# A change to a kernel

A Trainium2 kernel in raw Bass. Each change is traced through the code before it is run; then its result is given, and at the end why.

## The inputs

The reference program's inputs, by name, type and shape:

~~~text
x: float32 [6250, 128]
src: int32 [100000]
dst: int32 [100000]
edge_attr_64: float32 [100000, 64]
edge_weight: float32 [100000]
L1_gnn_ln_g: float32 [128]
L1_gnn_ln_b: float32 [128]
L1_gnn_W_l: float32 [128, 128]
L1_gnn_b_l: float32 [128]
L1_gnn_W_r: float32 [128, 128]
L1_gnn_b_r: float32 [128]
L1_gnn_att: float32 [8, 16]
L1_gnn_bias: float32 [128]
L2_gnn_W1: float32 [320, 128]
L2_gnn_b1: float32 [128]
L2_gnn_W2: float32 [128, 128]
L2_gnn_b2: float32 [128]
L2_gnn_Wn: float32 [128, 128]
L2_gnn_bn: float32 [128]
L2_gnn_gamma: float32 [128]
L2_gnn_beta: float32 [128]
L3_gnn_w_self: float32 [128, 128]
L3_gnn_b_self: float32 [128]
L3_gnn_w_neigh: float32 [128, 128]
L3_gnn_b_neigh: float32 [128]
L3_gnn_w_id: float32 [128, 128]
L3_gnn_b_id: float32 [128]
L3_gnn_a_low: float32 [128, 1]
L3_gnn_ab_low: float32 [1]
L3_gnn_a_high: float32 [128, 1]
L3_gnn_ab_high: float32 [1]
L3_gnn_a_id: float32 [128, 1]
L3_gnn_ab_id: float32 [1]
~~~

## The kernel

This version passes the check below. Parts that the changes do not touch are left out, as marked.

~~~python
from contextlib import ExitStack
import concourse.bass as bass
from concourse import mybir
F32 = mybir.dt.float32
I32 = mybir.dt.int32
U32 = mybir.dt.uint32
U8 = mybir.dt.uint8
BF16 = mybir.dt.bfloat16
ALU = mybir.AluOpType
ACT = mybir.ActivationFunctionType
AX_X = mybir.AxisListType.X
NODES, EDGES, D, REL, HEADS = 6250, 100000, 128, 64, 8
P = 128
HC = D // HEADS
TQ = 4
NIT = 14
QB = 14
NQ = NIT * QB
NT = NQ * TQ
EPAD = NT * P
CH = 7
TP = NT // CH
NB = -(-NODES // P)
NPAD = NB * P
BT = 7
NBAT = NB // BT
QE = TQ * P
UNDER_WAY = 42
WRING = 7
RING = 2 * WRING
FILLS = WRING
# ... lines 32 to 34 left out
ROWW = D + 2 * HEADS
# ... lines 36 to 41 left out
EPS = 1e-5
LRANK, SLOT, WEIGHT, FIRST = range(4)
# ... lines 44 to 47 left out
ONEHOT_LEAD = 5
GATHER_QUADS = 4
PE_QUADS, DVE_QUADS, SP_QUADS = 4, 7, 4
# ... lines 51 to 54 left out
def gnn_program(nc, x, src_e, dst_t, prev_t, next_t, dst_e, last_row, weight_e, rel_t,
# ... lines 56 to 59 left out
    with ExitStack() as ctx:
        def sb(name, shape, dt=F32):
            return ctx.enter_context(nc.sbuf_tensor(name, shape, dt))
        def sem(name):
            return ctx.enter_context(nc.semaphore(name))
# ... lines 65 to 82 left out
        rec = sb("rec", [P, NT, 4])
# ... lines 84 to 90 left out
        quad_rank, block_rank = sb("quad_rank", [1, NQ], I32), sb("block_rank", [1, NB], I32)
        dlast = sb("dlast", [TP, CH])
        w_lr, w_ab = sb("w_lr", [P, 2 * D]), sb("w_ab", [P, 2 * D])
        biases, bias_parts = sb("biases", [3, 5 * D]), sb("bias_parts", [P, 5 * D], BF16)
        b_lr, b_u, b_n = biases[:, 0:2 * D], biases[:, 2 * D:3 * D], biases[:, 3 * D:5 * D]
        b_lr_parts, b_u_parts, b_n_parts = (bias_parts[:, f:t] for f, t in ((0, 2 * D), (2 * D, 3 * D), (3 * D, 5 * D)))
        ones_b, lnb3 = sb("ones_b", [P, P], BF16), sb("lnb3", [P, 3])
# ... lines 98 to 104 left out
        a_b, ab_b = sb("a_b", [P, 3 * D]), sb("ab_b", [P, 3])
        xa = sb("xa", [P, NB, D])
# ... lines 107 to 118 left out
        onehot = quads[:].rearrange("p r (t e) -> p r t e", e=P)
# ... lines 120 to 125 left out
        rows = nodes_ph[:, 2 * BT * P:4 * BT * P].rearrange("p (s r f) -> p s r f", s=2, f=D)
# ... lines 127 to 131 left out
        msg = sb("msg", [P, 2, TQ, ROWW])
# ... lines 133 to 142 left out
        nodes = sb("nodes", [P, 4 * BT, D])
        y7, x7, h7, ht7 = (nodes[:, k * BT:(k + 1) * BT, :] for k in range(4))
        nt7 = sb("nt7", [P, BT, D])
        out7 = sb("out7", [P, BT, 2 * D])
        tails = agg[0:TP]
        heads = out7[0:TP].rearrange("p b f -> p (b f)")[:, 0:CH * ROWW].rearrange("p (c f) -> p c f", f=ROWW)
        own = work[:, 0:NB * D].rearrange("p (j f) -> p j f", f=D)
# ... lines 150 to 155 stand in the diff
            s = q % RING
            of, s = (g, s) if s < WRING else (more[l], s - WRING)
            return of[:, s * TQ:(s + 1) * TQ, :]
        bst = sb("bst", [P, BT, 6])
        mv = sb("mv", [P, 2, BT, 2])
        var, std, rstd, nshift = (sb(n, [P, 2, BT]) for n in ("var", "std", "rstd", "nshift"))
# ... lines 162 to 167 stand in the diff
        nlr_s = sb("nlr_s", [NB, P], BF16)
        htot = sb("htot", [NB, 2])
# ... lines 170 to 177 left out
        def nview(buf, parts=P, dt=F32):
            v = buf[0:parts].rearrange("p b f -> p (b f)")
# ... lines 180 to 188 left out
        bank = []
# ... lines 190 to 200 left out
        tables_in, src_in, x_in, weights_in = (sem(n) for n in ("tables_in", "src_in", "x_in", "weights_in"))
        consts_made, zeros_made, zeroed = sem("consts_made"), sem("zeros_made"), sem("zeroed")
        prep_pe, prep_dve, rows_ready, rows_saved, rank0_in = (
            sem(n) for n in ("prep_pe", "prep_dve", "rows_ready", "rows_saved", "rank0_in"))
        pool_step, offs_ready = sem("pool_step"), sem("offs_ready")
        tables_kept, lrow_in = sem("tables_kept"), sem("lrow_in")
        block_in, nlr_in = ([sem(f"{n}{s}") for s in range(2)] for n in ("block_in", "nlr_in"))
        rdr_in, first_blocks = sem("rdr_in"), sem("first_blocks")
        pair_done, pair_read = sem("pair_done"), sem("pair_read")
        sel_ready, flips_done, rows_copied, sums_done, sums_read = (
            sem(n) for n in ("sel_ready", "flips_done", "rows_copied", "sums_done", "sums_read"))
        gathered = [sem(f"gathered{s}") for s in range(RING)]
        partial_done, partial_copied, banks_cleared = (sem(n) for n in ("partial_done", "partial_copied", "banks_cleared"))
        partial_stored = [sem(f"partial_stored{r}") for r in range(2)]
        onehot_ready, slots_equal, scan_ahead, bias_added = (
            sem(n) for n in ("onehot_ready", "slots_equal", "scan_ahead", "bias_added"))
        hist_ready, hist_done, hist_pe, hist_dve = (sem(n) for n in ("hist_ready", "hist_done", "hist_pe", "hist_dve"))
        loaded = {l: [sem(f"loaded{l}_{s}") for s in range(WRING)] for l in (1, 2)}
        expanded = {l: sem(f"expanded{l}") for l in (1, 2)}
        onehot_t_ready = {l: sem(f"onehot_t_ready{l}") for l in (1, 2)}
        slope_ready, leaky_ready, alpha_done, alpha_copied, scan_done, max_t_done = (
            sem(n) for n in ("slope_ready", "leaky_ready", "alpha_done", "alpha_copied", "scan_done", "max_t_done"))
        ex_ready, weighted = sem("ex_ready"), sem("weighted")
        hidden_ready, hidden_used, messages_ready = (sem(n) for n in ("hidden_ready", "hidden_used", "messages_ready"))
        tails_in, last_tails_in, heads_in, chain_pe, chain_dve, chain_act, chain_out = (
            sem(n) for n in ("tails_in", "last_tails_in", "heads_in", "chain_pe", "chain_dve", "chain_act", "chain_out"))
        node_rows, node_rows_read = [sem(f"node_rows{s}") for s in range(SUMS_RING)], sem("node_rows_read")
        var_ready, std_ready = sem("var_ready"), sem("std_ready")
        norm_ready, xt_done, xt_copied, z_done, node_out = (
            sem(n) for n in ("norm_ready", "xt_done", "xt_copied", "z_done", "node_out"))
        half_done, half_split = sem("half_done"), sem("half_split")
        first_states_kept = sem("first_states_kept")
        rel_cleared = sem("rel_cleared")
        rows_stored, rank_scattered = ([sem(f"{n}{s}") for s in range(2)] for n in ("rows_stored", "rank_scattered"))
        state_kept, state_stored = sem("state_kept"), sem("state_stored")
# ... lines 236 to 241 stand in the diff
        def sweep(stages, beside=None):
            most = max(lead for _, lead in stages)
            for i in range(-most, NQ):
                for stage, lead in stages:
                    if 0 <= i + lead < NQ:
                        stage(0, i + lead)
# ... lines 248 to 254 stand in the diff
        def is_batch(b, batch):
            return isinstance(b, int) and b == batch
# ... lines 257 to 265 left out
        def states(b):
            if isinstance(b, int):
                return xa[:, b * BT:(b + 1) * BT, :]
            return xa[:, bass.ds(b * BT, BT), :]
        def loaded_values(engine, table, first, count, top):
            _, values = nc.values_load_multi_w_load_instructions(
                table[0:1, first:first + count], engines=[engine], min_val=0, max_val=top,
                skip_runtime_bounds_check_because="a rank is at most the number of nodes")
            return values
# ... lines 275 to 291 left out
        def _(sp):
# ... lines 293 to 297 left out
            sp.dma_start(xa[:], x.rearrange("(j k) f -> k j f", k=P)).then_inc(x_in, 16)
# ... lines 299 to 328 left out
            sp.dma_start(part_d[0:ZROWS, :].rearrange("(p r) f -> p r f", p=P),
                         zeros[:, 0:ROWW].unsqueeze(1).broadcast_to([P, 7, ROWW])).then_inc(zeroed, 16)
            for to in (xr_d, b_d):
                sp.dma_start(to[0:XROWS, :].rearrange("(p r) f -> p r f", p=P),
                             zeros[:, 0:D].unsqueeze(1).broadcast_to([P, XROWS // P, D])).then_inc(zeroed, 16)
# ... lines 334 to 344 left out
            def load_blocks(at):
                b, layer = at % NBAT, (0, 2, 3)[at // NBAT]
                first = loaded_values(mybir.EngineType.SP, block_rank, b * BT, BT, NPAD)
                if b == 1:
                    sp.wait_ge(partial_copied, FILLS + (layer + 1) * NQ)
                if at >= 2:
                    sp.wait_ge(flips_done, at - 1)
                for r in range(BT):
                    sp.dma_start(wins[:, at % 2, r, :], acc[:, bass.ds(first[r], P)]).then_inc(block_in[at % 2], 16)
# ... lines 354 to 359 left out
            def load_windows(l, by_rank):
                held, by_rank = [], by_rank.bitcast(U8).rearrange("r e -> (r e)")
                def stage(n, q):
# ... lines 363 to 366 left out
                    for t in range(TQ):
                        first = held[i % SP_QUADS * TQ + t]
# ... lines 369 to 398 left out
            sp.wait_ge(out_stored, 16 + 16 * NBAT)
            sp.wait_ge(state_stored, 16 + 16 * NBAT)
            for r in range(2):
                sp.wait_ge(partial_stored[r], 16 + 16 * NQ // 2)
        @block.gpsimd
# ... lines 404 to 409 stand in the diff
            pool.memset(trieq[:], 1.0)
            pool.memset(hmask[:], 1.0)
# ... lines 412 to 430 left out
            def gather_quads(l, table):
                rows_used, before = ((partial_done, FILLS), (weighted, 2), (expanded[2], WRING), (partial_done, FILLS + 3 * NQ))[l]
# ... lines 433 to 435 left out
                for i in range(NQ):
                    if i % GATHER_QUADS == 0 and i + GATHER_QUADS > RING:
                        pool.wait_ge(rows_used, before + i + GATHER_QUADS - RING)
# ... lines 439 to 480 left out
            def select(layer, b):
# ... lines 482 to 484 left out
                if layer == 2:
                    if b == 0:
                        pool.wait_ge(partial_done, FILLS + 3 * NQ)
                    pool.tensor_scalar(sel[:, at % 2].rearrange("p r n -> p (r n)"), nlr[:, at % 2, :], iota_col[:, 0:1],
                                       None, ALU.is_equal).then_inc(sel_ready, 1)
# ... lines 490 to 524 left out
        def _(pe):
            def mm(to, lhsT, rhs, start=True, stop=True):
                return nc.tensor.matmul(to, lhsT, rhs, start=start, stop=stop, skip_group_check=True)
# ... lines 528 to 542 left out
            mm(bank[4][0:TP, CH:2 * CH], ones[0:TP, 0:TP], tsm[:, 0, :]).then_inc(prep_pe, 1)
# ... lines 544 to 549 left out
            last.then_inc(prep_pe, 1)
# ... lines 551 to 561 left out
            def sum_ranks(l, rows_of, rows_ready):
                held = []
                def stage(n, q):
# ... lines 565 to 571 left out
                    if i < len(PARTIAL_BANKS[l]):
                        pe.wait_ge(onehot_ready, at + 1)
# ... lines 574 to 585 left out
            def count(n, q):
# ... lines 587 to 617 left out
            def select_sums(at, base, bias_row=None):
# ... lines 619 to 621 left out
                for r in range(BT):
                    to = bank[base + r // 4][:, (r % 4) * D:(r % 4 + 1) * D]
                    last = mm(to, sel[:, at % 2, r, :], rows[:, at % 2, r, :], stop=bias_row is None)
                    if bias_row is not None:
                        last = mm(to, ones_b[:], bias_row, start=False)
                last.then_inc(sums_done, 1)
            def tables_on_pe(m, q):
                if not is_batch(m, NIT // 2 - 1):
# ... lines 630 to 636 stand in the diff
                if q == STEP_TABLES + 3:
                    pe.wait_ge(hist_dve, 2)
# ... lines 639 to 643 left out
            sweep([(sum_ranks(0, gathered_rows, None), 0), (count, COUNT_LEAD)], tables_on_pe)
# ... lines 645 to 705 left out
            def maxima_t(n, q):
# ... lines 707 to 710 left out
                mm(bank[2][:, 0:2 * TQ * HEADS], tops[:, r, :], less_top[:]).then_inc(max_t_done, 1)
# ... lines 712 to 761 left out
            def own_projections(b, q):
                if q == STEP_FLIP:
# ... lines 764 to 766 left out
                    to_columns(x7, D, 0).then_inc(xt_done, 1)
# ... lines 768 to 787 left out
            for b in range(NBAT):
# ... lines 789 to 791 left out
                pe.wait_ge(mix_copied, b + 1)
# ... lines 793 to 801 left out
        def _(act):
            act.sem_inc(partial_copied, FILLS)
            act.sem_inc(alpha_copied, 2)
            act.sem_inc(ex_ready, 2)
            act.sem_inc(hidden_ready, 2)
            act.sem_inc(mix_copied, 1)
# ... lines 808 to 828 left out
            def clear(l, i):
                nc.scalar.copy(partial_bank(l, i)[:, P:QE].rearrange("p (t e) -> p t e", e=P),
                               zeros[:, 0:P].unsqueeze(1).broadcast_to([P, TQ - 1, P])).then_inc(banks_cleared, 1)
# ... lines 832 to 854 left out
            def root(count, k=0):
                act.wait_ge(var_ready, count + 1)
                nc.scalar.activation(std[:, k], var[:, k], ACT.Sqrt).then_inc(std_ready, 1)
# ... lines 858 to 892 left out
            def apply_norm(of, to, k, count, done, free=None):
                act.wait_ge(scale_ready, count + 1)
                if free is not None:
                    act.wait_ge(free[0], free[1])
                for r in range(BT):
                    last = nc.scalar.activation(to[:, r, :], of[:, r, :], ACT.Identity, bias=nshift[:, k, r:r + 1],
                                                scale=rstd[:, k, r:r + 1])
                last.then_inc(done, 1)
# ... lines 901 to 905 left out
            def first_std(b):
                act.wait_ge(var_ready, b + 1)
                nc.scalar.activation(std[:], var[:], ACT.Sqrt).then_inc(std_ready, 1)
# ... lines 909 to 934 left out
                act.wait_ge(alpha_done, i + 3)
                nc.scalar.copy(alpha_t[:, r, :], bank[(3, 6)[r]][0:TQ * HEADS, 0:P]).then_inc(alpha_copied, 1)
# ... lines 937 to 944 stand in the diff
            nc.scalar.activation(cexp[:, 0], cexp[:, 0], ACT.Exp)
            nc.scalar.activation(cexp[:, 1], cexp[:, 1], ACT.Exp)
            nc.scalar.activation(cexp[:, 2], cexp[:, 2], ACT.Exp).then_inc(chain_act, 1)
            root(NBAT)
            columns_out(NBAT).then_inc(xt_copied, 1)
            for b in range(NBAT, 2 * NBAT):
                rows_out(b, (2, 3, 4, 5), a_d)
                if b + 1 < 2 * NBAT:
                    root(b + 1)
                    columns_out(b + 1).then_inc(xt_copied, 1)
            def hidden(n, q):
                i, r = n * QB + q, q % 2
                act.wait_ge(expanded[2], i + 1 + WRING)
                nc.scalar.activation(hid[:, r, :], bank[r][:, :], ACT.Relu, bias=b1c[:, 0:1]).then_inc(hidden_ready, 1)
# ... lines 959 to 963 left out
            def new_states(b):
# ... lines 965 to 967 left out
                act.dma_start(x3_d[b * BT * P:(b + 1) * BT * P, :].rearrange("(j k) f -> k j f", k=P),
                              x7[:]).then_inc(state_stored, 16)
                nc.scalar.copy(states(b), x7[:]).then_inc(state_kept, 1)
            copy_rows(NBAT)
            copy_rows(NBAT + 1)
            root(2 * NBAT)
            inner_norm(0)
            for b in range(1, NBAT - 1):
                root(2 * NBAT + 2 * b - 1)
                copy_rows(NBAT + b + 1)
                inner_norm(b)
                root(2 * NBAT + 2 * b, 1)
                new_states(b - 1)
            root(2 * NBAT + 2 * (NBAT - 1) - 1)
            inner_norm(NBAT - 1)
            root(2 * NBAT + 2 * (NBAT - 1), 1)
            new_states(NBAT - 2)
            root(2 * NBAT + 2 * NBAT - 1, 1)
            new_states(NBAT - 1)
# ... lines 987 to 995 stand in the diff
                return nc.scalar.activation(y7[:, 2 * k:2 * k + c, :], z[:, :, D:], ACT.Relu)
            def own_columns(b, q):
                if q == STEP_COLUMNS:
                    columns_out(2 * NBAT + b).then_inc(xt_copied, 1)
                if q == STEP_SPLIT:
                    act.wait_ge(half_done, b + 1)
                    act.wait_ge(mix_read, b + 1)
# ... lines 1003 to 1005 left out
                if q == STEP_SPLIT2:
# ... lines 1007 to 1010 left out
                    nc.scalar.activation(h7[:], y7[:], ACT.Square).then_inc(split_ready, 1)
                for k, at in enumerate((STEP_ROOT, STEP_EXP, STEP_EXP2)):
                    if q == at:
                        gate(z_id, k, 3 * b + k)
            clear_first(3)
            sweep([(clear_again(3), 0)], own_columns)
            def copy_rows_2(b):
                act.wait_ge(flips_done, 2 * NBAT + b + 1)
                act.wait_ge(sums_done, 2 * NBAT + b + 1)
                for k in range(4):
                    c = 2 if k < 3 else 1
                    last = nc.scalar.copy(rows_2[:, 2 * k:2 * k + c, :],
                                          bank[k][:, 0:c * 2 * D].rearrange("p (r f) -> p r f", f=2 * D))
# ... lines 1024 to 1061 stand in the diff
            v = nc.vector
            dve.sem_inc(leaky_ready, 2)
# ... lines 1064 to 1066 left out
            dve.sem_inc(mix_read, 1)
# ... lines 1068 to 1097 left out
            dve.wait_ge(prep_pe, 1)
# ... lines 1099 to 1129 left out
            dve.wait_ge(prep_pe, 2)
# ... lines 1131 to 1148 left out
            def of_tiles(table, width, i, field):
                return table[:, bass.ds(i * TQ, TQ), field].unsqueeze(2).broadcast_to([P, TQ, width])
            def every_tile(width, i, field, table=rec):
                return (iota_ps[:, 0:width].unsqueeze(1).broadcast_to([P, TQ, width]), of_tiles(table, width, i, field))
# ... lines 1153 to 1167 left out
            def equal_slots(l, lead):
                def stage(n, q):
                    i, to = n * QB + q, q % ONEHOT_RING[l]
                    sums_added(l, i - lead)
                    v.tensor_tensor(onehot[:, to], *every_tile(P, i, LRANK), ALU.is_equal).then_inc(onehot_ready, 1)
                return stage
# ... lines 1174 to 1182 stand in the diff
                v.tensor_tensor(onehot[:, to], *every_tile(P, i, SLOT), ALU.is_equal).then_inc(onehot_ready, 1)
            def hist_one_hots(n, q):
# ... lines 1185 to 1187 left out
                v.tensor_tensor(hilo1[:, to], iota_ps.unsqueeze(1).unsqueeze(1).broadcast_to(shape),
                                hilo[:, i * TQ:(i + 1) * TQ, :].unsqueeze(3).broadcast_to(shape),
                                ALU.is_equal).then_inc(hist_ready, 1)
            def transposed_one_hots(l, per_quad):
                def stage(n, q):
                    i, r, s = n * QB + q, q % 2, q % WRING
                    dve.wait_ge(loaded[l][s], 16 * per_quad * (uses(n, q, WRING) + 1))
                    v.tensor_scalar(onehot_t[:, r, :], lrb[:, s, :], iota_col[:, 0:1], None,
                                    ALU.is_equal).then_inc(onehot_t_ready[l], 1)
                return stage
            def norm_stats(of, k=0):
                for r in range(BT):
                    v.bn_stats(bst[:, r, :], of[:, r, :])
                dve.drain()
                for r in range(BT):
                    v.bn_aggr(mv[:, k, r, :], bst[:, r, :])
                dve.drain()
                v.tensor_scalar(var[:, k], mv[:, k, :, 1], EPS, None, ALU.add).then_inc(var_ready, 1)
            def norm_scale(count, k=0):
                r1 = rstd[:, k]
                dve.wait_ge(std_ready, count + 1)
# ... lines 1209 to 1216 left out
            def norm_shift(count, k=0):
                norm_scale(count, k)
                v.scalar_tensor_tensor(out=nshift[:, k], in0=mv[:, k, :, 0], scalar=-1.0, in1=rstd[:, k],
                                       op0=ALU.mult, op1=ALU.mult)
                dve.drain()
                dve.sem_inc(scale_ready, 1)
            def layer_norm(to, of, count):
                norm_stats(of)
                norm_scale(count)
                for r in range(BT):
                    v.tensor_scalar(to[:, r, :], of[:, r, :], mv[:, 0, r, 0:1], rstd[:, 0, r:r + 1], ALU.subtract, ALU.mult)
                dve.drain()
            def bc7(v2):
                return v2.unsqueeze(1).broadcast_to([P, BT, D])
            def tables(m, q):
                if not is_batch(m, NIT // 2 - 1):
                    return
                if q == STEP_WEIGHTS:
                    dve.wait_ge(weights_in, 16 * N_WEIGHTS)
                    v.tensor_copy(lnb3[:], lnb[:, 0:1].broadcast_to([P, 3])).then_inc(prep_dve, 1)
                high = nview(nt7, 3)[:, 0:5 * D]
# ... lines 1238 to 1244 stand in the diff
                    for t in range(TQ):
                        v.tensor_scalar(att_q[:, t, t * HEADS:(t + 1) * HEADS], hmask[:], attc[:, 0:1], None, ALU.mult)
# ... lines 1247 to 1316 left out
                if q == STEP_TABLES + 4:
# ... lines 1318 to 1320 left out
                    v.tensor_copy(block_rank[:], bank[2][0:1, P + 2 * NB:P + 3 * NB])
                    dve.drain()
                    dve.sem_inc(hist_dve, 1)
# ... lines 1324 to 1331 stand in the diff
                    last = v.tensor_copy(wins[:, at % 2, r, :], acc[:, bass.ds(first[r], P)])
                    if r in (3, BT - 1):
                        last.then_inc(first_blocks, 1)
            def select(at):
# ... lines 1336 to 1338 left out
                v.tensor_scalar(sel[:, at % 2].rearrange("p r n -> p (r n)"), nlr[:, at % 2, :], iota_col[:, 0:1],
                                None, ALU.is_equal).then_inc(sel_ready, 1)
            first_windows(0)
            select(0)
            select(1)
            for b in range(NBAT):
                y = (y7, x7)[b % 2]
# ... lines 1346 to 1362 left out
                v.tensor_scalar(var[:, 1], mv[:, 0, :, 1], 1.0 + EPS, EPS * EPS, ALU.mult, ALU.add).then_inc(var_ready, 1)
                dve.wait_ge(std_ready, b + 1)
# ... lines 1365 to 1374 left out
                v.scalar_tensor_tensor(out=nshift[:, 1], in0=mv[:, 0, :, 0], scalar=-1.0, in1=rstd[:, 1],
                                       op0=ALU.mult, op1=ALU.mult)
                dve.drain()
                dve.sem_inc(scale_ready, 1)
                if b + 2 < NBAT:
                    select(b + 2)
                for r in range(BT):
                    v.tensor_scalar(xa[:, b * BT + r, :], y[:, r, :], mv[:, 0, r, 0:1], rstd[:, 0, r:r + 1],
# ... lines 1383 to 1385 left out
            dve.wait_ge(pair_read, 4 * NBAT)
            v.tensor_copy(iota_ps, iota_row[:])
# ... lines 1388 to 1393 stand in the diff
            v.tensor_tensor(penc[:, 1, 0:NT - 1], lrow[0:HEADS, 1:], lrow[0:HEADS, 0:NT - 1], ALU.not_equal)
            for c2 in range(CH):
                for c in range(c2 + 1):
                    v.tensor_scalar(chain_m[:, c2 * (c2 + 1) // 2 + c, :], lrow[:, c2 * TP:(c2 + 1) * TP],
                                    dlast[:, c:c + 1], None, ALU.is_equal)
# ... lines 1399 to 1409 left out
            def run_maxima(n, q):
# ... lines 1411 to 1414 left out
                dve.wait_ge(scan_ahead, i + 1)
                v.tensor_tensor_scan(seg_max[:, r, ::-1], pen[:, s, 1, ::-1], fwd[:, ::-1],
# ... lines 1417 to 1427 stand in the diff
            sweep([(weigh, 1), (leaky, 4), (run_maxima, 3), (one_hots, 2), (transposed_one_hots(1, TQ + 2), 6)])
            tail_m, head_m = tails[:, :, D + HEADS:], heads[:, :, D + HEADS:]
# ... lines 1430 to 1440 left out
            top = bank[5][0:TP, 0:CH * HEADS].rearrange("p (c h) -> p c h", h=HEADS)
# ... lines 1442 to 1469 left out
            for b in range(NBAT):
# ... lines 1471 to 1476 left out
                v.tensor_tensor(y7[:].rearrange("p b (h c) -> p b h c", c=HC),
                                sums[:, :, 0:D].rearrange("p b (h c) -> p b h c", c=HC),
                                rden[:].unsqueeze(3).broadcast_to([P, BT, HEADS, HC]), ALU.mult).then_inc(node_rows_read, 1)
# ... lines 1480 to 1496 left out
            def messages(n, q):
# ... lines 1498 to 1500 left out
                v.tensor_tensor(to, bank[2 + r][:, :].rearrange("p (t f) -> p t f", f=D),
                                b2_b[:].unsqueeze(1).broadcast_to([P, TQ, D]), ALU.add).then_inc(bias_added, 1)
# ... lines 1503 to 1522 left out
            def residual(b):
                v.tensor_tensor(h7[:], h7[:], bc7(beta_b[:]), ALU.add)
                dve.drain()
                v.tensor_tensor(h7[:], h7[:], states(b), ALU.add)
                dve.drain()
                norm_stats(h7, 1)
            first_windows(1)
            updated(0)
            norm_shift(2 * NBAT)
            for b in range(1, NBAT):
                updated(b)
                scaled(b - 1)
                norm_shift(2 * NBAT + 2 * b - 1)
                residual(b - 1)
                norm_shift(2 * NBAT + 2 * b, 1)
# ... lines 1538 to 1642 stand in the diff
    from concourse.bass_utils import run_bass_kernel_spmd
    def flat(name, count, fill):
        a = np.asarray(inputs[name])
        return np.concatenate([a, np.full((count - a.shape[0],) + a.shape[1:], fill, a.dtype)])
# ... lines 1647 to 1649 left out
    arrays = {
        "x": flat("x", NPAD, 0),
# ... lines 1652 to 1674 left out
~~~

## The check

Each version is built for the chip and then run in the instruction-level simulator with its race detector on. The run must end, and the outputs must be finite and agree with the reference within bounds. A version can fail by a data race, a semaphore race, a deadlock, NaN or inf, wrong values, a read of memory that it has not written, or a refusal by the build. The simulator fills memory that was never written with NaN and refuses most reads of bytes that still belong to an earlier tile.

## Change 1, to the kernel above

~~~diff
--- before.py
+++ after.py
@@ -150,6 +150,8 @@
         mix = work[:, NB * D:NB * D + BT * 2 * D].rearrange("p (b f) -> p b f", f=2 * D)
         mix_a = work[:, NB * D + BT * 2 * D:NB * D + 2 * BT * 2 * D].rearrange("p (b f) -> p b f", f=2 * D)
         mix_sq = out7
+        mixes = (mix, nodes[:, 2 * BT:4 * BT, :].rearrange("p (b k) f -> p b (k f)", k=2))
+        sums_y = (y7, nt7)
         more = {0: nodes, 1: nodes, 2: nodes,
                 3: work[:, NB * D:NB * D + WRING * QE].rearrange("p (r f) -> p r f", f=D)}
         def quad_rows(l, q):
@@ -162,6 +164,7 @@
         nwt2 = sb("nwt2", [P, 2, BT])
         nwt = nwt2[:, 0]
         rden = sb("rden", [P, BT, HEADS])
+        gate_of, five = sb("gate_of", [P, 2, BT * 2]), sb("five", [P, 1])
         z_id, z_mix = sb("z_id", [P, 5, BT]), sb("z_mix", [P, 5, BT * 2])
         hist = sb("hist", [NB, 8, P])
         histi = sb("histi", [NB, 2, P], I32)
@@ -236,6 +239,8 @@
         scale_ready, centred, applied, split_ready = (sem(n) for n in ("scale_ready", "centred", "applied", "split_ready"))
         mix_copied, square_ready, mix_read, exp_wanted, exp_ready = (
             sem(n) for n in ("mix_copied", "square_ready", "mix_read", "exp_wanted", "exp_ready"))
+        gate_step, dot_step, row_step, norm_step, gates_done = (
+            sem(n) for n in ("gate_step", "dot_step", "row_step", "norm_step", "gates_done"))
         out_ready, out_stored = sem("out_ready"), sem("out_stored")
         def uses(n, q, ring):
             return (QB // ring) * n + q // ring
@@ -248,7 +253,7 @@
                 if beside is not None and i >= 0:
                     beside(i // (2 * QB), i % (2 * QB))
         (STEP_STATES, STEP_FLIP, STEP_COLUMNS, STEP_PROJECT, STEP_SPLIT, STEP_PROJECT2, STEP_SPLIT2, STEP_DOTS,
-         STEP_ROOT, STEP_SCORE, STEP_EXP, STEP_ELU, STEP_EXP2, STEP_MIX) = range(1, 29, 2)
+         STEP_ROOT, STEP_SCORE, STEP_EXP, STEP_ELU, STEP_EXP2, STEP_MIX) = range(0, 28, 2)
         STEP_WEIGHTS, STEP_TABLES = 2, 20
         assert NQ % GATHER_QUADS == NQ % PE_QUADS == NQ % DVE_QUADS == NQ % SP_QUADS == 0
         assert NIT // 2 == NBAT and STEP_TABLES + COUNT_LEAD >= 2 * QB and STEP_TABLES + 4 < 2 * QB
@@ -404,6 +409,7 @@
         def _(pool):
             pool.memset(ones[:], 1.0)
             pool.memset(ones_b[:], 1.0)
+            pool.memset(five[:], 5.0)
             pool.memset(bias_parts[:], 0.0)
             pool.memset(ident[:], 0.0)
             pool.memset(tri[:], 1.0)
@@ -630,7 +636,7 @@
                     return
                 if q == STEP_WEIGHTS + 1:
                     pe.wait_ge(prep_dve, 4)
-                    mm(bank[1][0:3, 0:2 * D], lnb3[:], w_lr[:]).then_inc(prep_pe, 1)
+                    mm(bank[2][0:3, 0:2 * D], lnb3[:], w_lr[:]).then_inc(prep_pe, 1)
                 if q == STEP_TABLES + 1:
                     pe.wait_ge(hist_dve, 1)
                     mm(bank[2][0:NB, 0:2], tri[0:NB, 0:NB], htot[:]).then_inc(hist_pe, 1)
@@ -937,8 +943,8 @@
             def exponentials(n, q):
                 i, r = n * QB + q, q % 2
                 act.wait_ge(max_t_done, i + 3)
-                nc.scalar.activation(msg[:, r, :, D:D + HEADS], bank[2][:, 0:TQ * HEADS].rearrange("p (t h) -> p t h", h=HEADS),
-                                     ACT.Exp).then_inc(ex_ready, 1)
+                weights = bank[2][:, 0:TQ * HEADS]
+                nc.scalar.activation(weights, weights, ACT.Exp).then_inc(ex_ready, 1)
             sweep([(slopes, 4), (copy_scores, 3), (put_partials, 0),
                    (load_columns(1), WRING + 1), (exponentials, 2)])
             act.wait_ge(chain_dve, 2)
@@ -987,9 +993,11 @@
             def gate(z, k, count):
                 act.wait_ge(exp_wanted, count + 1)
                 if k == 0:
-                    nc.scalar.activation(z[:, 2, :], z[:, 1, :], ACT.Sqrt).then_inc(exp_ready, 1)
-                else:
-                    nc.scalar.activation(z[:, 2, :], z[:, 1, :], ACT.Exp, scale=(1.0, -1.0)[k - 1]).then_inc(exp_ready, 1)
+                    nc.scalar.activation(z[:, 2, :], z[:, 1, :], ACT.Sqrt, scale=0.25).then_inc(exp_ready, 1)
+                if k == 1:
+                    nc.scalar.activation(z[:, 2, :], z[:, 0, :], ACT.Exp).then_inc(exp_ready, 1)
+                if k == 2:
+                    nc.scalar.activation(z[:, 2, :], z[:, 1, :], ACT.Exp, bias=five[:, 0:1], scale=-5.0).then_inc(exp_ready, 1)
             def split(b, k, c):
                 z = bank[OWN_BANKS[k % 2]][:, 0:c * 2 * D].rearrange("p (r f) -> p r f", f=2 * D)
                 nc.scalar.copy(own[:, bass.ds(b * BT + 2 * k, c), :], z[:, :, 0:D])
@@ -1024,38 +1032,41 @@
                 last.then_inc(rows_copied, 1)
             def mix_rows(b):
                 act.wait_ge(sums_done, 2 * NBAT + b + 2)
-                act.wait_ge(mix_read, NBAT + b + 1)
+                act.wait_ge(mix_read, NBAT + max(b, 1))
                 for k in range(4):
                     c = 2 if k < 3 else 1
-                    last = nc.scalar.activation(mix[:, 2 * k:2 * k + c, :],
+                    last = nc.scalar.activation(mixes[b % 2][:, 2 * k:2 * k + c, :],
                                                 bank[4 + k][:, 0:c * 2 * D].rearrange("p (r f) -> p r f", f=2 * D), ACT.Relu)
                 last.then_inc(mix_copied, 1)
             def squares(b):
-                act.drain()
-                nc.scalar.activation(mix_sq[:], mix, ACT.Square).then_inc(square_ready, 1)
+                act.wait_ge(mix_copied, b + 2)
+                nc.scalar.activation(mix_sq[:], mixes[b % 2], ACT.Square).then_inc(square_ready, 1)
             def gates(b):
                 for k in range(3):
                     gate(z_mix, k, 3 * NBAT + 3 * b + k)
             def results(b):
-                apply_norm(y7, x7, 0, 3 * NBAT + b, out_ready, (out_stored, 16 + 16 * b))
+                apply_norm(sums_y[b % 2], x7, b % 2, 3 * NBAT + b, out_ready, (out_stored, 16 + 16 * b))
                 act.wait_ge(out_ready, b + 1)
                 act.dma_start(out[b * BT * P:(b + 1) * BT * P, :].rearrange("(j k) f -> k j f", k=P),
                               x7[:]).then_inc(out_stored, 16)
-            def mix_step(b):
-                mix_rows(b)
-                if not is_batch(b, NBAT - 1):
-                    copy_rows_2(b + 1)
-                first = is_batch(b, 0)
-                if not first:
-                    root(4 * NBAT + b - 1)
-                squares(b)
+            copy_rows_2(0)
+            mix_rows(0)
+            copy_rows_2(1)
+            squares(0)
+            for b in range(NBAT):
+                if b + 1 < NBAT:
+                    mix_rows(b + 1)
+                if b + 2 < NBAT:
+                    copy_rows_2(b + 2)
                 gates(b)
-                if not first:
-                    results(b - 1)
-            copy_rows_2(0)
-            for b in range(NBAT):
-                mix_step(b)
-            root(4 * NBAT + NBAT - 1)
+                if b >= 1:
+                    root(4 * NBAT + b - 1, (b - 1) % 2)
+                if b + 1 < NBAT:
+                    squares(b + 1)
+                if b >= 2:
+                    results(b - 2)
+            root(4 * NBAT + NBAT - 1, (NBAT - 1) % 2)
+            results(NBAT - 2)
             results(NBAT - 1)
         @block.vector
         def _(dve):
@@ -1174,9 +1185,12 @@
             def weighted_ranks(n, q):
                 i, to = n * QB + q, q % ONEHOT_RING[0]
                 sums_added(0, i - ONEHOT_LEAD)
-                v.tensor_tensor(onehot[:, to], *every_tile(P, i, LRANK), ALU.is_equal).then_inc(slots_equal, 1)
+                equal = bank[1][:, :].rearrange("p (t e) -> p t e", e=P)
+                if 1 <= i <= ONEHOT_LEAD:
+                    dve.wait_ge(onehot_ready, i)
+                v.tensor_tensor(equal, *every_tile(P, i, LRANK), ALU.is_equal).then_inc(slots_equal, 1)
                 dve.wait_ge(slots_equal, i + 1)
-                v.tensor_tensor(onehot[:, to], onehot[:, to], of_tiles(rec, P, i, WEIGHT), ALU.mult).then_inc(onehot_ready, 1)
+                v.tensor_tensor(onehot[:, to], equal, of_tiles(rec, P, i, WEIGHT), ALU.mult).then_inc(onehot_ready, 1)
             def one_hots(n, q):
                 i, to = n * QB + q, q % ONEHOT_RING[1]
                 dve.wait_ge(partial_done, FILLS + NQ + i + 1 - ONEHOT_RING[1])
@@ -1238,7 +1252,7 @@
                 rest, middle = (nview(out7, 3)[:, k * 5 * D:(k + 1) * 5 * D] for k in range(2))
                 if q == STEP_WEIGHTS + 2:
                     dve.wait_ge(prep_pe, 3)
-                    v.tensor_tensor(b_lr, b_lr, bank[1][0:3, 0:2 * D], ALU.add)
+                    v.tensor_tensor(b_lr, b_lr, bank[2][0:3, 0:2 * D], ALU.add)
                     v.tensor_scalar(w_lr[:], w_lr[:], lng[:, 0:1], None, ALU.mult)
                     v.memset(att_q[:], 0.0)
                     dve.drain()
@@ -1324,8 +1338,9 @@
             sweep([(accumulate(0, ONEHOT_LEAD), 0), (weighted_ranks, ONEHOT_LEAD), (hist_one_hots, HIST_LEAD)], tables)
             dve.wait_ge(x_in, 16)
             dve.wait_ge(partial_done, FILLS + NQ)
-            def first_windows(layer):
-                first = loaded_values(mybir.EngineType.DVE, block_rank, 0, BT, NPAD)
+            def first_windows(layer, first=None):
+                if first is None:
+                    first = loaded_values(mybir.EngineType.DVE, block_rank, 0, BT, NPAD)
                 at = NBAT * layer
                 dve.drain()
                 for r in range(BT):
@@ -1388,6 +1403,7 @@
             dve.wait_ge(lrow_in, 16)
             dve.wait_ge(rows_saved, 16 * (2 + 2 * CH))
             v.tensor_copy(lrow, lrow_i)
+            v.memset(rec[:, :, WEIGHT], 1.0)
             v.memset(penc, -BIG)
             dve.drain()
             v.tensor_tensor(penc[:, 0, 1:], lrow[0:HEADS, 1:], lrow[0:HEADS, 0:NT - 1], ALU.not_equal)
@@ -1417,11 +1433,12 @@
                                      -BIG, ALU.add, ALU.max).then_inc(scan_done, 1)
             def weigh(n, q):
                 i, r, s = n * QB + q, q % 2, q % WRING
-                top = bank[2][:, TQ * HEADS:2 * TQ * HEADS]
                 dve.wait_ge(ex_ready, i + 3)
-                v.tensor_tensor(msg[:, r, :, D + HEADS:], top.rearrange("p (t h) -> p t h", h=HEADS),
-                                of_tiles(rec, HEADS, i, FIRST), ALU.mult)
-                exr = msg[:, r, :, D:D + HEADS]
+                v.tensor_tensor(msg[:, r, :, D:].rearrange("p t (k h) -> p t k h", k=2),
+                                bank[2][:, 0:2 * TQ * HEADS].rearrange("p (k t h) -> p t k h", k=2, h=HEADS),
+                                rec[:, i * TQ:(i + 1) * TQ, WEIGHT:FIRST + 1].unsqueeze(3).broadcast_to([P, TQ, 2, HEADS]),
+                                ALU.mult)
+                exr = bank[2][:, 0:TQ * HEADS].rearrange("p (t h) -> p t h", h=HEADS)
                 v.tensor_tensor(msg[:, r, :, 0:D].rearrange("p t (h c) -> p t h c", c=HC),
                                 quad_rows(1, q).rearrange("p t (h c) -> p t h c", c=HC),
                                 exr.unsqueeze(3).broadcast_to([P, TQ, HEADS, HC]), ALU.mult).then_inc(weighted, 1)
@@ -1538,105 +1555,197 @@
             scaled(NBAT - 1)
             residual(NBAT - 1)
             norm_shift(2 * NBAT + 2 * NBAT - 1, 1)
-            def squared_norm(z):
-                v.tensor_scalar(z[:, 1, :], z[:, 1, :], 1e-34, None, ALU.max)
-                dve.drain()
-                dve.sem_inc(exp_wanted, 1)
-            def score(z, k, count):
+            def norm_guarded(z):
+                v.tensor_scalar(z[:, 1, :], z[:, 1, :], 1e-34, None, ALU.max).then_inc(exp_wanted, 1)
+            def root_inverse(z, u):
+                dve.wait_ge(exp_ready, 3 * u + 1)
+                v.reciprocal(z[:, 3, :], z[:, 2, :]).then_inc(gate_step, 1)
+            def root_corrected(z, u):
+                dve.wait_ge(gate_step, 7 * u + 1)
+                v.scalar_tensor_tensor(out=z[:, 3, :], in0=z[:, 3, :], scalar=0.25, in1=z[:, 1, :],
+                                       op0=ALU.mult, op1=ALU.mult).then_inc(gate_step, 1)
+            def norm_found(z, u):
+                dve.wait_ge(gate_step, 7 * u + 2)
+                v.scalar_tensor_tensor(out=z[:, 3, :], in0=z[:, 3, :], scalar=1e-16, in1=z[:, 2, :],
+                                       op0=ALU.add, op1=ALU.add).then_inc(gate_step, 1)
+            def norm_inverse(z, u):
+                dve.wait_ge(gate_step, 7 * u + 3)
+                v.reciprocal(z[:, 3, :], z[:, 3, :]).then_inc(gate_step, 1)
+            def dot_scaled(z, u):
+                dve.wait_ge(gate_step, 7 * u + 4)
+                v.tensor_tensor(z[:, 0, :], z[:, 0, :], z[:, 3, :], ALU.mult).then_inc(gate_step, 1)
+            def bias_in(z, k, u):
                 ab = ab_b[:, 2:3] if k == 1 else ab_b[:, 0:2]
-                dve.wait_ge(exp_ready, count + 1)
-                v.reciprocal(z[:, 3, :], z[:, 2, :])
-                dve.drain()
-                v.tensor_tensor(z[:, 3, :], z[:, 3, :], z[:, 1, :], ALU.mult)
-                dve.drain()
-                v.tensor_tensor(z[:, 3, :], z[:, 3, :], z[:, 2, :], ALU.add)
-                dve.drain()
-                v.tensor_scalar(z[:, 3, :], z[:, 3, :], 0.5, 1e-16, ALU.mult, ALU.add)
-                dve.drain()
-                v.reciprocal(z[:, 3, :], z[:, 3, :])
-                dve.drain()
-                v.tensor_tensor(z[:, 0, :], z[:, 0, :], z[:, 3, :], ALU.mult)
-                dve.drain()
+                dve.wait_ge(gate_step, 7 * u + 5)
                 v.tensor_tensor(z[:, 0, :].rearrange("p (b k) -> p b k", k=k), z[:, 0, :].rearrange("p (b k) -> p b k", k=k),
-                                ab.unsqueeze(1).broadcast_to([P, BT, k]), ALU.add)
-                dve.drain()
-                v.tensor_scalar(z[:, 1, :], z[:, 0, :], 0.0, None, ALU.min)
-                v.tensor_scalar(z[:, 4, :], z[:, 0, :], 0.0, -5.0, ALU.max, ALU.add)
-                dve.drain()
-                dve.sem_inc(exp_wanted, 1)
-            def elu(z, count):
-                dve.wait_ge(exp_ready, count + 2)
-                v.scalar_tensor_tensor(out=z[:, 1, :], in0=z[:, 2, :], scalar=5.0, in1=z[:, 4, :],
-                                       op0=ALU.mult, op1=ALU.add)
-                dve.drain()
-                dve.sem_inc(exp_wanted, 1)
-            def sigmoid(z, count):
-                dve.wait_ge(exp_ready, count + 3)
-                v.tensor_scalar(z[:, 3, :], z[:, 2, :], 1.0, None, ALU.add)
-                dve.drain()
-                v.reciprocal(z[:, 3, :], z[:, 3, :])
-                dve.drain()
-                v.tensor_scalar(z[:, 3, :], z[:, 3, :], 3.0, None, ALU.mult)
-                dve.drain()
+                                ab.unsqueeze(1).broadcast_to([P, BT, k]), ALU.add).then_inc(gate_step, 1)
+            def above_zero(z, u):
+                dve.wait_ge(gate_step, 7 * u + 6)
+                v.tensor_scalar(z[:, 4, :], z[:, 0, :], 0.0, 0.2, ALU.max, ALU.mult).then_inc(exp_wanted, 1)
+            def elu_shifted(z, u):
+                dve.wait_ge(exp_ready, 3 * u + 2)
+                v.scalar_tensor_tensor(out=z[:, 1, :], in0=z[:, 2, :], scalar=1.0, in1=z[:, 4, :],
+                                       op0=ALU.min, op1=ALU.add).then_inc(exp_wanted, 1)
+            def third_of_sum(z, u):
+                dve.wait_ge(exp_ready, 3 * u + 3)
+                v.tensor_scalar(z[:, 3, :], z[:, 2, :], 1.0, 1.0 / 3.0, ALU.add, ALU.mult).then_inc(gate_step, 1)
+            def gate_found(to, z, u):
+                dve.wait_ge(gate_step, 7 * u + 7)
+                v.reciprocal(to, z[:, 3, :]).then_inc(gates_done, 1)
             def own_gate(b, q):
                 if q == STEP_STATES:
                     dve.wait_ge(xt_done, 2 * NBAT + b + 1)
                     v.tensor_copy(x7[:], states(b)).then_inc(norm_ready, 1)
                 if q == STEP_DOTS:
                     dve.wait_ge(split_ready, b + 2)
-                    v.tensor_tensor(nt7[:], y7[:], bc7(a_b[:, 2 * D:]), ALU.mult)
+                    v.tensor_tensor(nt7[:], y7[:], bc7(a_b[:, 2 * D:]), ALU.mult).then_inc(dot_step, 1)
                     v.tensor_reduce(z_id[:, 1, :], h7[:], AX_X, ALU.add)
-                    dve.drain()
-                    v.tensor_reduce(z_id[:, 0, :], nt7[:], AX_X, ALU.add)
-                    squared_norm(z_id)
+                    dve.wait_ge(dot_step, 2 * b + 1)
+                    v.tensor_reduce(z_id[:, 0, :], nt7[:], AX_X, ALU.add).then_inc(dot_step, 1)
+                    dve.wait_ge(dot_step, 2 * b + 2)
+                    norm_guarded(z_id)
                 if q == STEP_SCORE:
-                    score(z_id, 1, 3 * b)
+                    root_inverse(z_id, b)
+                    root_corrected(z_id, b)
+                    norm_found(z_id, b)
+                    norm_inverse(z_id, b)
+                    dot_scaled(z_id, b)
+                    bias_in(z_id, 1, b)
+                    above_zero(z_id, b)
                 if q == STEP_ELU:
-                    elu(z_id, 3 * b)
+                    elu_shifted(z_id, b)
                 if q == STEP_MIX:
-                    sigmoid(z_id, 3 * b)
-                    v.tensor_tensor(y7[:], y7[:], z_id[:, 3, :].unsqueeze(2).broadcast_to([P, BT, D]), ALU.mult)
-                    dve.drain()
-                    v.tensor_tensor(states(b), states(b), y7[:], ALU.add)
-                    dve.drain()
-                    dve.sem_inc(mix_read, 1)
+                    third_of_sum(z_id, b)
+                    gate_found(z_id[:, 3, :], z_id, b)
+                    dve.wait_ge(gates_done, b + 1)
+                    for r in range(BT):
+                        last = v.scalar_tensor_tensor(out=xa[:, b * BT + r, :], in0=y7[:, r, :], scalar=z_id[:, 3, r:r + 1],
+                                                      in1=xa[:, b * BT + r, :], op0=ALU.mult, op1=ALU.add)
+                    last.then_inc(mix_read, 1)
+                if is_batch(b, NBAT - 1) and q == STEP_MIX:
+                    last_blocks[:] = loaded_values(mybir.EngineType.DVE, block_rank, 0, BT, NPAD)
+            last_blocks = []
             v.memset(acc[:], 0.0)
             dve.wait_ge(state_kept, NBAT)
             sweep([(accumulate(3, ONEHOT_LEAD), 0), (equal_slots(3, ONEHOT_LEAD), ONEHOT_LEAD)], own_gate)
             parts = "p b (k f) -> p (b k) f"
             def dots(b):
                 dve.wait_ge(mix_copied, b + 2)
-                v.tensor_tensor(mix_a, mix, a_b[:, 0:2 * D].unsqueeze(1).broadcast_to([P, BT, 2 * D]), ALU.mult)
-                dve.drain()
+                v.tensor_tensor(mix_a, mixes[b % 2], a_b[:, 0:2 * D].unsqueeze(1).broadcast_to([P, BT, 2 * D]),
+                                ALU.mult).then_inc(dot_step, 1)
+            def dots_summed(b):
+                dve.wait_ge(dot_step, 2 * (NBAT + b) + 1)
                 v.tensor_reduce(z_mix[:, 0, :], mix_a.rearrange(parts, k=2), AX_X, ALU.add)
-            def gates(b):
-                count = 3 * NBAT + 3 * b
+            def squares_summed(b):
                 dve.wait_ge(square_ready, b + 1)
-                v.tensor_reduce(z_mix[:, 1, :], mix_sq[:].rearrange(parts, k=2), AX_X, ALU.add)
-                dve.drain()
-                squared_norm(z_mix)
-                score(z_mix, 2, count)
-                elu(z_mix, count)
-                sigmoid(z_mix, count)
-                v.tensor_tensor(mix_a.rearrange(parts, k=2), mix.rearrange(parts, k=2),
-                                z_mix[:, 3, :].unsqueeze(2).broadcast_to([P, BT * 2, D]), ALU.mult)
-                dve.drain()
-                dve.sem_inc(mix_read, 1)
-                v.tensor_tensor(nt7[:], mix_a[:, :, 0:D], mix_a[:, :, D:], ALU.add)
-                dve.drain()
-                if b >= 1:
-                    dve.wait_ge(out_ready, b)
-                v.tensor_tensor(y7[:], nt7[:], states(b), ALU.add)
-                dve.drain()
-                norm_stats(y7)
-            first_windows(2)
-            dots(0)
-            gates(0)
-            for b in range(1, NBAT):
+                v.tensor_reduce(z_mix[:, 1, :], mix_sq[:].rearrange(parts, k=2), AX_X, ALU.add).then_inc(dot_step, 1)
+            def std_inverse(b):
+                dve.wait_ge(std_ready, 4 * NBAT + b + 1)
+                v.reciprocal(rstd[:, b % 2], std[:, b % 2]).then_inc(norm_step, 1)
+            def half_square(b):
+                dve.wait_ge(norm_step, 4 * b + 1)
+                v.scalar_tensor_tensor(out=nwt, in0=rstd[:, b % 2], scalar=-0.5, in1=rstd[:, b % 2],
+                                       op0=ALU.mult, op1=ALU.mult).then_inc(norm_step, 1)
+            def times_var(b):
+                dve.wait_ge(norm_step, 4 * b + 2)
+                v.tensor_tensor(nwt, nwt, var[:, b % 2], ALU.mult).then_inc(norm_step, 1)
+            def inverse_corrected(b):
+                dve.wait_ge(norm_step, 4 * b + 3)
+                v.scalar_tensor_tensor(out=rstd[:, b % 2], in0=nwt, scalar=1.5, in1=rstd[:, b % 2],
+                                       op0=ALU.add, op1=ALU.mult).then_inc(norm_step, 1)
+            def shift_found(b):
+                dve.wait_ge(norm_step, 4 * b + 4)
+                v.scalar_tensor_tensor(out=nshift[:, b % 2], in0=mv[:, b % 2, :, 0], scalar=-1.0, in1=rstd[:, b % 2],
+                                       op0=ALU.mult, op1=ALU.mult).then_inc(scale_ready, 1)
+            def rows(b, first, end):
+                for k in range(first, end):
+                    r, y = k % BT, sums_y[b % 2][:, k % BT, :]
+                    if k == 0:
+                        if b >= 2:
+                            dve.wait_ge(out_ready, b - 1)
+                        dve.wait_ge(gates_done, NBAT + b + 1)
+                    if k == BT:
+                        dve.wait_ge(row_step, 3 * b + 1)
+                    if k == 2 * BT:
+                        dve.wait_ge(mix_read, NBAT + b + 2)
+                    if k < BT:
+                        last = v.scalar_tensor_tensor(out=y, in0=mixes[b % 2][:, r, 0:D], scalar=gate_of[:, b % 2, 2 * r:2 * r + 1],
+                                                      in1=xa[:, b * BT + r, :], op0=ALU.mult, op1=ALU.add)
+                    elif k < 2 * BT:
+                        last = v.scalar_tensor_tensor(out=y, in0=mixes[b % 2][:, r, D:], scalar=gate_of[:, b % 2, 2 * r + 1:2 * r + 2],
+                                                      in1=y, op0=ALU.mult, op1=ALU.add)
+                    else:
+                        last = v.bn_stats(bst[:, r, :], y)
+                    if k in (BT - 1, 3 * BT - 1):
+                        last.then_inc(row_step, 1)
+                    if k == 2 * BT - 1:
+                        last.then_inc(mix_read, 1)
+            def variances(b):
+                dve.wait_ge(row_step, 3 * b + 2)
+                for r in range(BT):
+                    last = v.bn_aggr(mv[:, b % 2, r, :], bst[:, r, :])
+                last.then_inc(row_step, 1)
+                dve.wait_ge(row_step, 3 * b + 3)
+                v.tensor_scalar(var[:, b % 2], mv[:, b % 2, :, 1], EPS, None, ALU.add).then_inc(var_ready, 1)
+            first_windows(2, last_blocks)
+            for b in range(NBAT):
+                u, n, before = NBAT + b, b - 2, b - 1
+                def of_row(k, end):
+                    if before >= 0:
+                        rows(before, k, end)
+                if n >= 0:
+                    std_inverse(n)
                 dots(b)
-                norm_shift(4 * NBAT + b - 1)
-                gates(b)
-            norm_shift(4 * NBAT + NBAT - 1)
+                if n >= 0:
+                    half_square(n)
+                dots_summed(b)
+                if n >= 0:
+                    times_var(n)
+                squares_summed(b)
+                if n >= 0:
+                    inverse_corrected(n)
+                dve.wait_ge(dot_step, 2 * u + 2)
+                norm_guarded(z_mix)
+                if n >= 0:
+                    shift_found(n)
+                of_row(0, 2)
+                root_inverse(z_mix, u)
+                of_row(2, 4)
+                root_corrected(z_mix, u)
+                of_row(4, 6)
+                norm_found(z_mix, u)
+                of_row(6, 7)
+                norm_inverse(z_mix, u)
+                of_row(7, 9)
+                dot_scaled(z_mix, u)
+                of_row(9, 11)
+                bias_in(z_mix, 2, u)
+                of_row(11, 13)
+                above_zero(z_mix, u)
+                of_row(13, 16)
+                elu_shifted(z_mix, u)
+                of_row(16, 19)
+                third_of_sum(z_mix, u)
+                of_row(19, 21)
+                gate_found(gate_of[:, b % 2, :], z_mix, u)
+                if before >= 0:
+                    variances(before)
+            std_inverse(NBAT - 2)
+            rows(NBAT - 1, 0, 3)
+            half_square(NBAT - 2)
+            rows(NBAT - 1, 3, 6)
+            times_var(NBAT - 2)
+            rows(NBAT - 1, 6, 9)
+            inverse_corrected(NBAT - 2)
+            rows(NBAT - 1, 9, 12)
+            shift_found(NBAT - 2)
+            rows(NBAT - 1, 12, 21)
+            variances(NBAT - 1)
+            std_inverse(NBAT - 1)
+            half_square(NBAT - 1)
+            times_var(NBAT - 1)
+            inverse_corrected(NBAT - 1)
+            shift_found(NBAT - 1)
 def kernel(**inputs):
     import numpy as np
     import concourse.bacc as bacc
~~~

### Trace

1. Hunks, in order.
- Views: `mixes` = (`mix` in `work`, h7 and ht7 of `nodes`); `sums_y` = (y7, nt7).
- Buffers: new `gate_of` [P,2,14] and `five` [P,1].
- Semaphores: `gate_step`, `dot_step`, `row_step`, `norm_step`, `gates_done`.
- STEP_* move from 1..27 to 0..26.
- Pool: `memset(five)`.
- PE prep product moves from bank[1] to bank[2]; its DVE reader at `STEP_WEIGHTS + 2` moves too.
- `exponentials`: in-place Exp on bank[2][:, 0:32].
- `gate`: new scales and the `five` bias.
- ACT tail: `mix_rows`, `squares`, `results` double-buffered.
- `weighted_ranks`: bank[1] as intermediate.
- `first_windows` takes preloaded values.
- `rec[:, :, WEIGHT]` set to 1.0.
- `weigh`: one four-dimensional product over bank[2][:, 0:64].
- DVE gates and final phase: split into small steps with counts.

2. Step shift. The sweep calls `beside(i // 28, i % 28)`, so values 0 to 26 all occur. Every stage moves by one together, so producer-to-consumer distances stay at two or more quads. At b=0, `STEP_STATES` waits `xt_done` at 2*NBAT+1, a count made by lines left out; its value is unchanged.

3. bank[2] for the prep product. It is written at m=6, q=3 and read at q=4 after `prep_pe` 3; the next printed write to bank[2] is at q=21. `count`'s bank is left out. Nothing printed collides.

4. `weighted_ranks`. `equal` is a full PSUM bank, fp32. The first product reads `iota_ps` and `rec`; the second reads `equal` and `rec`. `iota_ps` goes by its name and its refill after `pair_read`, so it is taken as PSUM; each instruction then has at most one PSUM tensor input, which the Trainium skill's PSUM page allows. The read of `equal` waits `slots_equal` i+1. Overwriting it at i=1..5 waits `onehot_ready` i. From i=6 the order rests on `sums_added`, whose body is left out, and on DVE's own queue. The old prep user of bank[1] has gone. No printed fault.

5. `five`. It is written on Pool beside `ones`, and read by ACT only in the layer-3 gates. `consts_made` increments are left out, but many later chains pass between the two. The shape [P,1] fits a bias.

6. Gate arithmetic. With n = z1, s = sqrt(0.25 n) = 0.5|v|. Then z3 = 1/s, then 0.25 n/s = 0.5|v|, then z3 + 1e-16 + s = |v| + 1e-16, which is the old norm. ELU: z4 = 0.2 max(x,0) and z1 = min(e^x,1) + z4. Then exp(5 - 5 z1) equals the old exp(-(5 e^min + max - 5)). (1+e)/3 inverted is 3/(1+e). The values agree with the old ones. `gate_step` rises seven times per unit u: inverse 1, corrected 2, norm 3, inverse 4, dot 5, bias 6, third 7; the waits 7u+1 to 7u+7 match. For u=0 and u=13 the same holds, because only one unit runs at a time.

7. `mix_read` and `mix_rows`. The semaphore starts at 1 and rises to NBAT+1 = 8 after the own gates. `mix_rows(0)` and `mix_rows(1)` wait 8. `mix_rows(2)` waits 9, given by `rows(0)` at k=13; `mix_rows(6)` waits 13, given by `rows(4)`. In ACT's loop trip b, `mix_rows(b+1)` needs `rows(b-1)`, which runs within DVE's trip b between gate steps of unit b. ACT issues `mix_rows(b+1)` before `gates(b)`. DVE's `root_inverse(b)` needs `gates(b)` k=0, but `rows(b-1)` up to k=13 lies partly after `root_inverse`. So does ACT trip b block? The wait of `mix_rows(b+1)` is NBAT+max(b+1,1) = NBAT+b+1. For b=1 that is 9, which is `rows(0)` at k=13. On DVE at b=1, `of_row(0,2)` is followed by `root_inverse`, which waits `exp_ready` for the Sqrt of `gates(1)`. ACT issues that only after `mix_rows(2)`, which waits for 9. `rows(0)` reaches k=13 only in `of_row(13,16)`, after `above_zero`. This looks like a cycle.

8. Checking step 7 by numbers. `rows(0)` runs with before=0 in DVE trip b=1. The `mix_read` increment is at k == 2*BT-1 = 13, inside `of_row(13, 16)`. Before it stand `root_inverse(z_mix, 8)`, waiting `exp_ready` >= 25, and everything after it. `exp_ready` 25 comes from `gate(z_mix, 0, 24)` in ACT's `gates(1)`. ACT trip order for b=1: `mix_rows(2)`, `copy_rows_2(3)`, `gates(1)`. `mix_rows(2)` executes `act.wait_ge(mix_read, NBAT + max(2, 1))` = 9. `mix_read` at that time: `sem_inc` 1 plus seven own-gate increments = 8. No other printed increment of `mix_read` exists outside the lines left out: initial `dve.sem_inc(mix_read, 1)`, `own_gate`, `rows`.

9. Is ACT's wait count one lower than assumed? The initial 1 is required by the old code: `mix_rows(0)` waited NBAT+1 and `own_columns` waits `mix_read` b+1 at b=0, so the start is 1 and the end of the sweep is 8. The wait of 9 therefore stands unmet. ACT's queue is strict FIFO, as the Trainium skill's ScalarE/VectorE queue text says, and DVE's queue is too, so neither `gates(1)` nor `rows(0)` k=13 can go first. The cycle is: ACT `mix_rows(2)` waits DVE k=13; DVE `root_inverse` at u=8 waits ACT `gates(1)`. It occurs on every schedule.

10. `weigh`. The output is `p t k h`, [P,4,2,8], and `rec` broadcasts to [P,4,2,8]. The PSUM input is `"p (k t h) -> p k t h"`, [P,2,4,8]. Each holds 64 elements, but the dimension orders differ. Printed code elsewhere always rearranges operands to equal shapes: `copy_rows_2` views the contiguous bank as `p r f` to match its output, and `select` flattens `sel` to match `nlr`. If the builder compares shapes, it refuses this at build time. If it only counts elements, the weight at stream position (k=0,t=1,h) lands in the slot (t=0,k=1,h). That would mix softmax weights with maxima: finite, wrong values. The Trainium skill does not say which.

11. Remaining places. `last_blocks` is filled at b=6, q=26, after the final held load at i=189; `first_windows` then reads the list. `out_ready` waits b-1 for b>=2 match the `results(b-2)` order. `norm_step` rises four times per batch and its waits match.

12. Weighing. The hang in steps 8 and 9 rests on printed waits and is certain once the program runs. The mismatch in step 10 would be met at build if shapes are compared; otherwise the run stops in the hang before outputs are compared. The forecast is the deadlock, with build refusal next.

Verdict before the run: it deadlocks (chance of passing: 3 in 100).

### Result

The version deadlocked.

~~~text
DeadlockException: Deadlock detected!
simulate(): machine quiescent with 21 timeline(s) still parked — deadlock:
  core 0 I-16683: parked on SemWait { wait: SyncWait { sync_type: semaphore, id: 127, ant_name: Some("sums_done"), wait_mode: sem_ge_imm, wait_value: Some(19), wait_reg: None }, receive_overhead_ns: 8 }
  core 0 I-42616: parked on SemWait { wait: SyncWait { sync_type: semaphore, id: 126, ant_name: Some("rows_copied"), wait_mode: sem_ge_imm, wait_value: Some(18), wait_reg: None }, receive_overhead_ns: 12 }
  core 0 I-48026: parked on SemWait { wait: SyncWait { sync_type: semaphore, id: 222, ant_name: Some("mix_read"), wait_mode: sem_ge_imm, wait_value: Some(9), wait_reg: None }, receive_overhead_ns: 8 }
  core 0 I-60590: parked on SemWait { wait: SyncWait { sync_type: semaphore, id: 224, ant_name: Some("exp_ready"), wait_mode: sem_ge_imm, wait_value: Some(25), wait_reg: None }, receive_overhead_ns: 7 }
[cut]
~~~

## Trying a fix

Steps 7 to 9 found this fault. The message's `mix_read` wait of 9 is ACT's `mix_rows(2)`, and its `exp_ready` wait of 25 is DVE's `root_inverse(z_mix, 8)`. `gates(b)` has to precede `mix_rows(b + 1)`, because the releasing row step lies between gate steps.

~~~diff
--- before.py
+++ after.py
@@ -1055,9 +1055,9 @@
             squares(0)
             for b in range(NBAT):
+                gates(b)
                 if b + 1 < NBAT:
                     mix_rows(b + 1)
                 if b + 2 < NBAT:
                     copy_rows_2(b + 2)
-                gates(b)
                 if b >= 1:
                     root(4 * NBAT + b - 1, (b - 1) % 2)
~~~

DVE's trip b needs only `mix_rows(b)` and `squares(b)` before its gates, both issued in ACT's trip b-1. With `gates(b)` first, `rows(b-1)` reaches k=13 and gives the count that `mix_rows(b + 1)` awaits. The order of copies towards PE is unchanged, and no count moves. The risk is a second fault behind the hang, such as a race in the split norm steps or on `scale_ready`, since the tail past its second batch has not run. Chance of passing: 80 in 100.

The patched version passed the check.

The run confirms the cure in the simulator; the patched version was not run on a chip. No count or buffer changed. Two words in the try are too strong. "Has to precede" asks too much: before k=13 DVE needs only gate k=0, and more buffering could also break the ring. "Needs only" omits `root` and `results` of earlier batches.

## Why change 1 failed

The rule is in the code: a wait is met only by its counted increments, and each engine takes its stream in order. In the kernel before the change, `mix_rows(1)` already waited for `mix_read` at `NBAT + b + 1`, but DVE's `gates(0)` raised it before needing anything of unit 1. A chip would hang too (not run): the skill's PSUM page calls the ScalarE and VectorE queues strict FIFO.

The trace in hindsight. Step 8 decided it, and step 9 confirms the start value. Step 10 is false: it quotes `"p (k t h) -> p k t h"` with [P,2,4,8], but the `weigh` line reads `"p (k t h) -> p t k h"`, so the input is [P,4,2,8] like the output. The second fault it built on that does not exist, and step 12's "mismatch in step 10" falls with it; the patched version keeps the line and passes. Step 4 rested on the left-out body of `sums_added` and on taking `iota_ps` as PSUM; steps 2 and 5 also leaned on left-out counts. Recounted, the sevens of `gate_step` and the fours of `norm_step` hold.

To carry over. When work of one batch is interleaved between the steps of the next, check for each buffer-free wait whether its increment now lies behind a result that the waiting engine issues only after that wait; if so, issue that result before the wait, or give the buffer another slot and the wait one batch more slack.
